# A change to a kernel

A Trainium2 kernel in raw Bass. Each change is traced through the code before it is run; then its result is given, and at the end why.

## The inputs

From the reference program:

~~~python
kernel_name = 'mk_vit_tower_postln_d4_tok_img1024_r4_c03c64'
~~~

The reference program's inputs, by name, type and shape:

~~~text
x: float32 [32, 3, 128, 128]
L0_tok_W: float32 [256, 768]
L0_tok_b: float32 [256]
L0_attn_qkv_w: float32 [768, 256]
L0_attn_q_norm_w: float32 [16]
L0_attn_q_norm_b: float32 [16]
L0_attn_k_norm_w: float32 [16]
L0_attn_k_norm_b: float32 [16]
L0_attn_proj_w: float32 [256, 256]
L0_attn_proj_b: float32 [256]
L0_ffn_norm_scale: float32 [256]
L0_ffn_w_router: float32 [8, 256]
L0_ffn_w_up: float32 [8, 1408, 256]
L0_ffn_w_down: float32 [8, 256, 704]
L1_attn_Wq: float32 [256, 256]
L1_attn_Wk: float32 [256, 256]
L1_attn_Wv: float32 [256, 256]
L1_attn_Wo: float32 [256, 256]
L1_attn_Wbet: float32 [256, 16]
L1_attn_Wf: float32 [256, 16]
L1_attn_norm_w: float32 [256]
L1_ffn_W_r: float32 [256, 256]
L1_ffn_W_k: float32 [256, 256]
L1_ffn_W_v: float32 [256, 256]
L1_ffn_mu_r: float32 [256]
L1_ffn_mu_k: float32 [256]
L2_attn_w_qkv: float32 [768, 256]
L2_attn_w_out: float32 [256, 256]
L2_ffn_controller: float32 [256, 16, 4]
L2_ffn_f1: float32 [256, 16, 4, 64]
L2_ffn_f2: float32 [16, 4, 64, 256]
L2_ffn_bias: float32 [16, 4, 64]
L3_attn_W: float32 [256, 256]
L3_attn_b: float32 [256]
L3_ffn_weight_int8: int8 [256, 256]
L3_ffn_weight_scale: float32 [256, 1]
L3_ffn_bias: float32 [256]
~~~

## The kernel

This version passes the check below. Parts that the changes do not touch are left out, as marked.

~~~python
from contextlib import ExitStack
import concourse.bass as bass
from concourse import mybir
ALU = mybir.AluOpType
ACT = mybir.ActivationFunctionType
AX = mybir.AxisListType
F32 = mybir.dt.float32
BF16 = mybir.dt.bfloat16
I32 = mybir.dt.int32
U32 = mybir.dt.uint32
I8 = mybir.dt.int8
P = 128
# ... lines 13 to 26 left out
E = 8
HID = 704
HIDC = -(-HID // P)
HLAST = HID - (HIDC - 1) * P
SLOTS = 40
USED = 2 * T + E - 1
# ... lines 33 to 38 left out
class Tally:
    def __init__(self, eng, sem, turn=0, per=0):
        self.eng, self.sem, self.base, self.n = eng, sem, turn * per, 0
    def mark(self, ins):
        ins.then_inc(self.sem, 1)
        self.n += 1
    def settle(self):
        self.eng.wait_ge(self.sem, self.base + self.n)
def starts_free(eng, sem, n):
    eng.sem_inc(sem, n)
def bcast(ap, axis, n):
    ap = ap.unsqueeze(axis)
    shape = [int(s) for s in ap.shape]
    shape[axis] = n
    return ap.to_broadcast(shape)
# ... lines 54 to 66 left out
def keep_warm(pe, out, ident, times):
    for _ in range(times):
        pe.matmul(out, ident, ident, start=True, stop=True, skip_group_check=True)
def transposes(pe, out, src, ident, chunks):
    for c in range(chunks):
        ins = pe.transpose(out[:, c, :], src[:, c * P:(c + 1) * P], ident)
    return ins
def attention_pe(pe, sem, turn, p, s, B, ident, ident_bf, mask, maskT, stage):
# ... lines 75 to 80 left out
    if stage in ("scores_a", "scores_b", "shifted_a", "shifted_b"):
        half = stage[-1] == "b"
# ... lines 83 to 89 left out
        for k in range(2):
            r = 2 * half + k
            bank = B[2 * half + k].rearrange("p (c n) -> p c n", c=HC)
            pe.matmul(B[2 * half + k], ident_bf, mask if first else maskT, start=True, stop=False)
# ... lines 94 to 119 left out
def attention_act(act, sem, turn, p, s, B, stage, scale):
# ... lines 121 to 129 left out
    if stage in ("exp_a", "exp_b"):
        half = stage == "exp_b"
        act.wait_ge(sem("shifted_made"), turn * 4 + 2 * half + p + 1)
        pt = s["PT"].rearrange("p (c r) n -> p r c n", r=HR)
        for k in range(2):
            r = 2 * half + k
            ins = act.activation(pt[:, r, :, :], B[r].rearrange("p (c n) -> p c n", c=HC), ACT.Exp, scale=scale)
# ... lines 137 to 143 left out
def attention_dve(dve, sem, turn, p, s, B, tally, stage):
    v = turn * PAIR + p + 1
    if stage == "max":
        neg = heads(s["q_ext"])[:, :, HD].rearrange("p (c r) -> p r c", r=HR)
        for half in range(2):
            dve.wait_ge(sem("scores_made"), turn * 4 + 2 * half + p + 1)
            for k in range(2):
                r = 2 * half + k
                ins = dve.tensor_reduce(neg[:, r, :], B[r].rearrange("p (c n) -> p c n", c=HC), AX.X, ALU.max,
                                        negate=True)
        ins.then_inc(sem("max_in_q"), 1)
    if stage == "divide":
        dve.wait_ge(sem("o_made"), v)
        o = heads(B[1])
        tally.mark(dve.reciprocal(s["den"], o[:, :, HD]))
        tally.settle()
        dve.tensor_tensor(s["o"].rearrange("p (h x) -> p h x", h=HEADS), o[:, :, 0:HD], bcast(s["den"], 2, HD),
# ... lines 161 to 164 left out
def score_matmuls(pe, S, QT, KT, masks=None):
# ... lines 166 to 179 left out
        ins = pe.transpose(out[:, c * P:(c + 1) * P], probs[:, c * P:(c + 1) * P], ident)
# ... lines 181 to 191 left out
        at = slice(i * TOK, (i + 1) * TOK)
# ... lines 193 to 205 left out
def vit_tower(nc, io, out):
    ctx = ExitStack()
    with ctx:
        def sb(name, shape, dt=F32, where=ctx):
            return where.enter_context(nc.sbuf_tensor(name, shape, dt))
        banks = ctx.enter_context(nc.psum_tensor("banks", [P, 8, 512], F32))
        H = sb("H", [P, T, D])
        ident = sb("ident", [P, P])
# ... lines 214 to 216 left out
        const_in = ctx.enter_context(nc.semaphore("routing_in"))
        xn_rows = nc.dram_tensor("xn_rows", (T * P, D), F32).ap()
        token_rows = nc.dram_tensor("token_rows", ((2 * T + USED) * P, D), F32).ap()
# ... lines 220 to 224 left out
        const = routing_constants(nc, ctx)
        which = sb("which", [P, T, 8], U32)
        scores = sb("scores", [P, 2, T, E])
        scores_all, top = scores[:, 0, :, :], scores[:, 1, :, :]
        def fetch_constants(sp):
            for name in const:
                sp.dma_start(const[name][:], io[name]).then_inc(const_in, 16)
        embed_and_first_attention(nc, io, banks, H, ident, minus_half, loaded, scores_all, top, which, xn_rows, fetch_constants,
                                  first_constants)
        vit_rest(nc, io, banks, H, ident, ident_bf, minus_half, const, const_in, scores_all, top, which, gate, xn_rows,
                 token_rows, scores)
def rsqrt_pool(pool, sem_in, value, ap, half, sem_out):
    pool.wait_ge(sem_in, value)
    pool.tensor_tensor(ap, ap, half, ALU.pow).then_inc(sem_out, 1)
def embed_and_first_attention(nc, io, banks, H, ident, minus_half, loaded, scores_all, top, which, xn_rows, fetch_constants, first_constants):
    with ExitStack() as ctx:
        def sb(name, shape, dt=F32):
            return ctx.enter_context(nc.sbuf_tensor(name, shape, dt))
        sem = Sems(nc, ctx, "a")
# ... lines 244 to 254 left out
        w_router = sb("w_router", [P, DC, E])
# ... lines 256 to 282 left out
        S = banks[:, 0:4, :]
        PTB = banks[:, 0:2, :].rearrange("p b n -> p (b n)")
        O = banks[:, 2, :]
        ROUTED = banks[:, 2, 3 * P:3 * P + T * E]
        OT = banks[:, 3, D:2 * D]
        X = banks[:, 4, 0:D]
# ... lines 289 to 307 left out
        with nc.Block() as block:
# ... lines 309 to 353 left out
            def _(pe):
                def embed(t, chunks):
                    for c in chunks:
                        ins = pe.matmul(X, patches[t % SLOTS_IN][:, c, :], w_tok[:, c, :], start=(c == 0),
# ... lines 358 to 414 left out
                def route_scores(t):
# ... lines 416 to 418 left out
                    for c in range(DC):
                        ins = pe.matmul(ROUTED[:, t * E:(t + 1) * E], xnT[:, c, :], w_router[:, c, :], start=(c == 0),
# ... lines 421 to 445 left out
                def warm(bank, times):
                    def step(t):
                        keep_warm(pe, banks[:, bank, 0:P], ident[:, :], times.get(t, 0))
# ... lines 449 to 456 left out
            def _(act):
# ... lines 458 to 470 left out
                def exponent(t):
                    act.wait_ge(sem("shifted"), t + 1)
                    act.activation(probs[:, :], probs[:, :], ACT.Exp, scale=HD ** -0.5).then_inc(sem("probs"), 1)
                def head_guess(t):
# ... lines 475 to 477 left out
                    act.activation(log_var[:, :], hs[:, :], ACT.Ln, bias=head_eps[:, :], scale=1.0 / HD
                                   ).then_inc(sem("head_log"), 1)
                    act.wait_ge(sem("head_log"), t + 1)
                    act.activation(guess[:, :], log_var[:, :], ACT.Exp, scale=-0.5).then_inc(sem("head_guess"), 1)
# ... lines 482 to 498 left out
                def copy_qk(t):
                    act.wait_ge(sem("qkT_made"), t + 1)
                    act.activation(QT[:, :, :], halves(QKT[:, 0:D]), ACT.Identity, bias=head_w[:, 1:2],
                                   scale=head_w[:, 0:1]).then_inc(sem("qT_copied"), 1)
                    for e in range(2):
                        ins = act.activation(KT[:, :, :, e, :].rearrange("p c i k -> p (c i) k"),
                                             QKT[:, D:2 * D].rearrange("p (c k) -> p c k", k=TOK), ACT.Identity,
                                             bias=k_cols[:, 1, e:e + 1], scale=k_cols[:, 0, e:e + 1])
                    ins.then_inc(sem("kT_copied"), 1)
                def rms(t):
# ... lines 509 to 511 left out
                    act.activation(sq2[:, :], H[:, t, :], ACT.Square, accum_out=ss[:, :]).then_inc(sem("rms_sum"), 1)
# ... lines 513 to 518 left out
            def _(dve):
                def embedded(t):
                    dve.wait_ge(sem("embedded"), t + 1)
                    dve.tensor_tensor(H[:, t, :], X, b_tok[:, :], ALU.add).then_inc(sem("h_made"), 1)
# ... lines 523 to 532 left out
                def shift(t):
                    dve.wait_ge(sem("scored"), t + 1)
                    dve.tensor_reduce(by_head(neg[:, :]), scores_view(S), AX.X, ALU.max, negate=True
# ... lines 536 to 539 left out
                    dve.tensor_tensor(by_head_key(probs[:, :]), scores_view(S), bcast(by_head(neg[:, :]), 3, TOK),
                                      ALU.add).then_inc(sem("shifted"), 1)
                def head_sums(t):
# ... lines 543 to 545 left out
                    dve.tensor_reduce(hs[:, :], per_head(sq[:, :]), AX.X, ALU.add).then_inc(sem("head_sum"), 1)
# ... lines 547 to 551 left out
                def normed(t):
                    dve.wait_ge(sem("ln_rstd"), t + 1)
                    dve.tensor_scalar(H[:, t, :], r[:, :], agg[:, 0:1], agg[:, 1:2], ALU.subtract, ALU.mult
                                      ).then_inc(sem("ln_done"), 1)
                def scale_heads(t):
# ... lines 557 to 568 left out
                    dve.tensor_tensor(per_head(qk[:, :]), per_head(QK), bcast(rstd[:, :], 2, HD), ALU.mult
# ... lines 570 to 576 left out
                    dve.tensor_scalar(ss[:, :], ss[:, :], 1.0 / D, 1e-6, ALU.mult, ALU.add).then_inc(sem("rms_ready"), 1)
                def divide(t):
                    dve.wait_ge(sem("o_made"), t + 1)
                    dve.reciprocal(den[:, :], out_view(O)[:, :, HD]).then_inc(sem("den"), 1)
                    dve.wait_ge(sem("den"), t + 1)
                    if t:
                        dve.wait_ge(sem("oT_made"), t)
                    dve.tensor_tensor(per_head(o[:, :]), out_view(O)[:, :, 0:HD], bcast(den[:, :], 2, HD), ALU.mult
                                      ).then_inc(sem("o_divided"), 1)
                def scaled(t):
                    dve.wait_ge(sem("rms_rstd"), t + 1)
                    dve.scalar_tensor_tensor(out=xn_all[:, t, :], in0=H[:, t, :], scalar=ss[:, :], in1=rms_w[:, :],
                                             op0=ALU.mult, op1=ALU.mult).then_inc(sem("xn_made"), 1)
                def keep_scores(lo, hi):
                    dve.wait_ge(sem("routed"), hi)
                    dve.tensor_copy(scores_all[:, lo:hi, :].rearrange("p t e -> p (t e)"), ROUTED[:, lo * E:hi * E]
                                    ).then_inc(sem("scores_kept"), 1)
                    dve.wait_ge(sem("scores_kept"), 1 if hi < T else 2)
                    for t in range(lo, hi):
                        ins = dve.max(top[:, t, :], scores_all[:, t, :])
                    ins.then_inc(sem("tops"), 1)
                    dve.wait_ge(sem("tops"), 1 if hi < T else 2)
                    for t in range(lo, hi):
                        ins = dve.max_index(which[:, t, :], top[:, t, :], scores_all[:, t, :])
                    ins.then_inc(sem("choices"), 1)
                def first_scores(t):
                    if t == T - 1:
                        keep_scores(0, T - 2)
                dve.memset(minus_half[:, :], -0.5).then_inc(sem("half_set"), 1)
                dve.memset(head_eps[:, :], 1e-5).then_inc(sem("eps_set"), 1)
                for b in VB:
                    dve.memset(b[:], 0.0).then_inc(sem("VB_zero"), 1)
                dve.wait_ge(sem("VB_zero"), 2)
                for i, b in enumerate(VB):
                    for e in range(2):
                        ins = dve.memset(b[e * TOK:(e + 1) * TOK, :, :, e, HD], 1.0)
                ins.then_inc(sem("VB_cleared"), 1)
                dve.wait_ge(sem("second_weights"), 16 * len(second))
                heads = w_qkv[:, :, 0:2 * D].rearrange("p c (h x) -> p c h x", x=HD)
                dve.tensor_reduce(w_mean[:, :, :], heads, AX.X, ALU.add).then_inc(sem("w_sums"), 1)
                dve.wait_ge(sem("w_sums"), 1)
                dve.tensor_scalar(w_mean[:, :, :], w_mean[:, :, :], 1.0 / HD, None, ALU.mult).then_inc(sem("w_means"), 1)
                dve.wait_ge(sem("w_means"), 1)
                for c in range(DC):
                    ins = dve.tensor_tensor(heads[:, c, :, :], heads[:, c, :, :], bcast(w_mean[:, c, :], 2, HD),
                                            ALU.subtract)
                ins.then_inc(sem("weights_centred"), 1)
                dve.tensor_scalar(k_cols[:, 0, :], parity[:, :], head_w[:, 2:3], None, ALU.mult)
                dve.wait_ge(sem("k_bias_made"), 1)
                dve.tensor_scalar(k_cols[:, 1, :], parity[:, :], QKT[:, 0:1], None, ALU.mult).then_inc(sem("k_cols"), 1)
                dve.wait_ge(sem("first_weights"), 16 * len(first))
                dve.wait_ge(sem("third_weights"), 16 * len(third))
                ticks([(0, embedded), (2, add), (1, shift), (0, head_sums), (2, normed), (0, scale_heads), (1, copy_PT),
                       (2, rms), (1, divide), (1, first_scores), (2, scaled)])
                keep_scores(T - 2, T)
DEEP = 3
ROWS = 4
# ... lines 634 to 639 stand in the diff
    def sb(name, shape, dt=F32):
        return ctx.enter_context(nc.sbuf_tensor(name, shape, dt))
    return {"ramp": sb("ramp", [P, E]), "before": sb("before", [P, P], BF16), "ones": sb("ones", [P, P], BF16),
            "keep": sb("keep", [P, E * T]), "keep_e": sb("keep_e", [P, E]), "full": sb("full", [P, T]),
            "tile_no": sb("tile_no", [P, SLOTS]), "row_no": sb("row_no", [P, P]),
            "slot_start": sb("slot_start", [P, USED]), "pair_start": sb("pair_start", [P, PAIRS]),
            "lane": sb("lane", [P, 1]), "dump": sb("dump", [P, USED])}
def expert_layer(nc, ctx, sem, io, banks, ident, const, const_in, scores_all, top, which, gate, xn_rows, token_rows,
                 early_loads):
    def sb(name, shape, dt=F32):
        return ctx.enter_context(nc.sbuf_tensor(name, shape, dt))
    w_up = [sb(f"w_up{p}", [P, DC, 2 * HID]) for p in range(DEEP)]
    w_down = [sb(f"w_down{p}", [P, HIDC, D]) for p in range(DEEP)]
    rows = [sb(f"rows{p}", [P, D]) for p in range(ROWS)]
    rowsT = [sb(f"rowsT{p}", [P, DC, P]) for p in range(2)]
    silu = [sb(f"silu{p}", [P, HIDC, P]) for p in range(2)]
    hT = [sb(f"hT{p}", [P, HIDC, P]) for p in range(2)]
    res = [sb(f"res{p}", [P, D]) for p in range(KEPT)]
    which_f = sb("which_f", [P, T, 2])
    hot = sb("hot", [P, 2, T, E])
    both = sb("both", [P, T, E], BF16)
    shifted = sb("shifted", [P, T, E])
    total = sb("total", [P, T])
    tiles_before = sb("tiles_before", [P, E, T])
    per_tile = sb("per_tile", [P, E, T])
    cmp = sb("cmp", [P, E, T])
    need, ends, first = (sb(n, [P, E]) for n in ("need", "ends", "first"))
    where = sb("where", [P, T, E])
    picked = sb("picked", [P, 2, T, E])
    slot = sb("slot", [P, PAIRS])
    slot_at = sb("slot_at", [P, PAIRS])
    row = sb("row", [P, PAIRS])
    past = sb("past", [P, SLOTS, E])
    tile_f = sb("tile_f", [P, SLOTS])
    tile_at = sb("tile_at", [P, SLOTS], I32)
    row_hot = sb("row_hot", [P, PAIRS, P], BF16)
# ... lines 676 to 681 stand in the diff
    NAMES = banks[:, 6, 0:USED]
    UP = [banks[:, 3 * p:3 * p + 3, :].rearrange("p b n -> p (b n)")[:, 0:2 * HID] for p in range(2)]
    Y = banks[:, 6, 0:D]
    XT = banks[:, 7, 0:D]
    FULL = HIDC - 1
    def sync(sp):
        sp.wait_ge(sem("tile_at"), 1)
        for j in range(USED):
            p = j % DEEP
            e = sp.value_load(tile_at[0:1, j:j + 1], min_val=0, max_val=E - 1)
            if j == 1:
                sp.wait_ge(sem("rows0"), 16)
            if j >= DEEP:
                sp.wait_ge(sem("up_made"), j - DEEP + 1)
            sp.dma_start(w_up[p][:, :, :], io["up_w"][:, bass.ds(e, 1), :, :].rearrange("p e c n -> p (e c) n")
                         ).then_inc(sem(f"up_in{p}"), 16)
            if j == 8:
                early_loads(sp)
    def gpsimd(pool):
        def fetch_down(j):
            p = j % DEEP
            e = pool.value_load(tile_at[0:1, j:j + 1], min_val=0, max_val=E - 1)
            if j >= DEEP:
                pool.wait_ge(sem("y_made"), j - DEEP + 1)
            pool.dma_start(w_down[p][:, :, :],
                           io["down_w"][:, bass.ds(e, 1), :, :].rearrange("p e c n -> p (e c) n")
                           ).then_inc(sem(f"down_in{p}"), 16)
        def gather(j):
            if j >= ROWS:
                pool.wait_ge(sem("rowsT_made"), j - ROWS + 1)
            pool.indirect_dma_start(
                out=rows[j % ROWS][:, :], out_offset=None, in_=xn_rows,
                in_offset=bass.IndirectOffsetOnAxis(ap=source[:, j:j + 1].bitcast(U32), axis=0)
            ).then_inc(sem(f"rows{j % ROWS}"), 16)
        def send(j):
            pool.wait_ge(sem("y_copied"), j + 1)
            pool.indirect_dma_start(
                out=token_rows, out_offset=bass.IndirectOffsetOnAxis(ap=target[:, j:j + 1].bitcast(U32), axis=0),
# ... lines 720 to 726 stand in the diff
        gather(1)
        fetch_down(1)
        gather(2)
        fetch_down(2)
        gather(3)
        pool.wait_ge(sem("target"), 1)
        for j in range(DEEP, USED):
            fetch_down(j)
            if j + 1 < USED:
                gather(j + 1)
            send(j - DEEP)
        for j in range(USED - DEEP, USED):
            send(j)
    def all_sent(eng):
        for p in range(KEPT):
            eng.wait_ge(sem(f"sent{p}"), 16 * len(range(p, USED, KEPT)))
    def tensor(pe):
        def turn_rows(j):
            pe.wait_ge(sem(f"rows{j % ROWS}"), 16 * (j // ROWS) + 16)
            if j:
                pe.wait_ge(sem("rowsT_copied"), j)
            transposes(pe, XT.rearrange("p (c n) -> p c n", c=DC), rows[j % ROWS], ident[:, :], DC
                       ).then_inc(sem("rowsT_made"), 1)
        def up(j):
            w, x, out = w_up[j % DEEP], rowsT[j % 2], UP[j % 2]
            pe.wait_ge(sem(f"up_in{j % DEEP}"), 16 * (j // DEEP) + 16)
            pe.wait_ge(sem("rowsT_copied"), j + 1)
            if j >= 2:
                pe.wait_ge(sem("h_made"), j - 1)
            for m in range(2 * FULL + 1):
                for c in range(DC):
                    ins = pe.matmul(out[:, m * P:(m + 1) * P], w[:, c, m * P:(m + 1) * P], x[:, c, :],
                                    start=(c == 0), stop=(c == 1))
                if m == 3:
                    ins.then_inc(sem("gate_made"), 1)
                if m == 7:
                    ins.then_inc(sem("tail_made"), 1)
            ins.then_inc(sem("up_made"), 1)
        def down(j):
            pe.wait_ge(sem(f"down_in{j % DEEP}"), 16 * (j // DEEP) + 16)
            pe.wait_ge(sem("h_made"), j + 1)
            if j:
                pe.wait_ge(sem("y_copied"), j)
            for c in range(HIDC):
                ins = pe.matmul(Y, hT[j % 2][:, c, :], w_down[j % DEEP][:, c, :], start=(c == 0), stop=(c == FULL))
            ins.then_inc(sem("y_made"), 1)
        pe.wait_ge(const_in, 16 * len(const))
        pe.wait_ge(sem("both_hot"), 1)
        m = both[:, :, :].rearrange("p t e -> p (t e)")
        pe.matmul(rank_bank, const["before"][:, :], m, start=True, stop=True)
        pe.matmul(total_bank, const["ones"][:, :], m, start=True, stop=True).then_inc(sem("ranks"), 1)
# ... lines 778 to 789 stand in the diff
        pe.wait_ge(sem("h_padded"), 2)
        for j in range(USED):
            if j + 2 < USED:
                turn_rows(j + 2)
            if j + 1 < USED:
                up(j + 1)
            down(j)
    def scalar(act):
        def copy_rows(j):
            act.wait_ge(sem("rowsT_made"), j + 1)
            if j >= 2:
                act.wait_ge(sem("up_made"), j - 1)
            act.copy(rowsT[j % 2][:, :, :].rearrange("p c n -> p (c n)"), XT).then_inc(sem("rowsT_copied"), 1)
        def gate_values(j):
            out, s = UP[j % 2], silu[j % 2]
            act.wait_ge(sem("gate_made"), j + 1)
            if j >= 2:
                act.wait_ge(sem("h_made"), j - 1)
            act.activation(s[:, 0:4, :].rearrange("p c n -> p (c n)"), out[:, 0:4 * P], ACT.Silu)
            act.wait_ge(sem("tail_made"), j + 1)
            act.activation(s[:, 4, :], out[:, 4 * P:5 * P], ACT.Silu)
            act.activation(s[0:HLAST, 5, :], out[HLAST:P, 5 * P:6 * P], ACT.Silu).then_inc(sem("silu"), 1)
        act.wait_ge(sem("scores_shifted"), 1)
        act.activation(shifted[:, :, :], shifted[:, :, :], ACT.Exp).then_inc(sem("scores_exp"), 1)
# ... lines 814 to 822 stand in the diff
        gate_values(0)
        for j in range(USED):
            if j + 2 < USED:
                copy_rows(j + 2)
            if j + 1 < USED:
                gate_values(j + 1)
    def choose_slots(dve, tally):
        tally.mark(dve.tensor_copy(which_f[:, :, :], which[:, :, 0:2]))
        tally.settle()
        dve.wait_ge(const_in, 16 * len(const))
        for k in range(2):
            tally.mark(dve.tensor_tensor(hot[:, k, :, :], bcast(const["ramp"][:, :], 1, T), bcast(which_f[:, :, k], 2, E),
                                         ALU.is_equal))
        tally.settle()
        dve.tensor_tensor(both[:, :, :], hot[:, 0, :, :], hot[:, 1, :, :], ALU.add).then_inc(sem("both_hot"), 1)
        dve.tensor_tensor(shifted[:, :, :], scores_all[:, :, :], bcast(top[:, :, 0], 2, E), ALU.subtract
                          ).then_inc(sem("scores_shifted"), 1)
        dve.tensor_tensor(gate[:, 1, :], top[:, :, 1], top[:, :, 0], ALU.subtract).then_inc(sem("tops_shifted"), 1)
        dve.wait_ge(sem("ranks"), 1)
        tally.mark(dve.tensor_copy(per_tile[:, :, :], total_bank.rearrange("p (t e) -> p e t", e=E)))
        tally.settle()
        tally.mark(dve.tensor_tensor_scan(tiles_before[:, :, :].rearrange("p e t -> p (e t)"), const["keep"][:, :],
                                          per_tile[:, :, :].rearrange("p e t -> p (e t)"), 0.0, ALU.mult, ALU.add))
        tally.settle()
        tally.mark(dve.tensor_tensor(cmp[:, :, :], bcast(tiles_before[:, :, T - 1], 2, T),
                                     bcast(const["full"][:, :], 1, E), ALU.is_gt))
        tally.settle()
# ... lines 850 to 857 stand in the diff
        tally.settle()
        tally.mark(dve.tensor_scalar(first[:, :], first[:, :], float(P), -MIDDLE, ALU.mult, ALU.add))
        tally.settle()
        tally.mark(dve.tensor_tensor(where[:, :, :], where[:, :, :], bcast(first[:, :], 1, T), ALU.add))
        tally.settle()
        for k in range(2):
            tally.mark(dve.tensor_tensor(picked[:, k, :, :], hot[:, k, :, :], where[:, :, :], ALU.mult))
# ... lines 865 to 889 stand in the diff
        dve.wait_ge(sem("names"), 1)
        tally.mark(dve.tensor_scalar(source[:, :], NAMES, float(T * P - 1), None, ALU.add))
        tally.settle()
        dve.tensor_scalar(source[:, :], source[:, :], T * P - 1, None, ALU.bitwise_and).then_inc(sem("source"), 1)
        tally.mark(dve.tensor_scalar(empty[:, :], NAMES, 0.0, None, ALU.is_equal))
        tally.settle()
        tally.mark(dve.tensor_tensor(empty[:, :], empty[:, :], const["dump"][:, :], ALU.mult))
        tally.settle()
        dve.scalar_tensor_tensor(out=target[:, :], in0=NAMES, scalar=-1.0, in1=empty[:, :], op0=ALU.add, op1=ALU.add
                                 ).then_inc(sem("target"), 1)
    def weigh_choices(dve, tally):
        dve.wait_ge(sem("scores_exp"), 1)
        dve.wait_ge(sem("tops_exp"), 1)
        tally.mark(dve.tensor_reduce(total[:, :], shifted[:, :, :], AX.X, ALU.add))
        tally.settle()
        tally.mark(dve.tensor_scalar(total[:, :], total[:, :], 2.0, None, ALU.mult))
        tally.settle()
        tally.mark(dve.reciprocal(gate[:, 0, :], total[:, :]))
        tally.settle()
        tally.mark(dve.tensor_tensor(gate[:, 1, :], gate[:, 1, :], gate[:, 0, :], ALU.mult))
        tally.settle()
    def vector(dve):
        def hidden(j):
            out, s, h = UP[j % 2], silu[j % 2], hT[j % 2]
            dve.wait_ge(sem("silu"), j + 1)
            if j >= 2:
                dve.wait_ge(sem("y_made"), j - 1)
            dve.tensor_tensor(h[0:HLAST, 5, :], out[0:HLAST, 5 * P:6 * P], s[0:HLAST, 5, :], ALU.mult)
            dve.tensor_tensor(h[:, 4, :], out[:, 6 * P:7 * P], s[:, 4, :], ALU.mult)
            dve.wait_ge(sem("up_made"), j + 1)
            dve.tensor_tensor(h[:, 0:4, :].rearrange("p c n -> p (c n)"), out[:, 7 * P:11 * P],
                              s[:, 0:4, :].rearrange("p c n -> p (c n)"), ALU.mult).then_inc(sem("h_made"), 1)
        def result(j):
            dve.wait_ge(sem("y_made"), j + 1)
            if j >= KEPT:
                dve.wait_ge(sem(f"sent{j % KEPT}"), 16 * (j // KEPT))
            dve.tensor_copy(res[j % KEPT][:, :], Y).then_inc(sem("y_copied"), 1)
        tally = Tally(dve, sem("dve_route"))
        choose_slots(dve, tally)
        name_rows(dve, tally)
        weigh_choices(dve, tally)
        hidden(0)
        for j in range(USED):
            if j + 1 < USED:
                hidden(j + 1)
            result(j)
    return {"sync": sync, "gpsimd": gpsimd, "tensor": tensor, "scalar": scalar, "vector": vector, "all_sent": all_sent}
EARLY = 3
def vit_rest(nc, io, banks, H, ident, ident_bf, minus_half, const, const_in, scores_all, top, which, gate, xn_rows,
             token_rows, spare):
    chains = {n: nc.dram_tensor(f"chains_{n}", (CG, P, HD * TOK), F32).ap() for n in "qkvo"}
    rates = nc.dram_tensor("rates", (CG, IMAGES // CG, HEADS, 2, TOK), F32).ap()
    inter = nc.dram_tensor("inter", (T * GPT, ME, D), F32).ap()
    with ExitStack() as ctx:
        def sb(name, shape, dt=F32):
            return ctx.enter_context(nc.sbuf_tensor(name, shape, dt))
        sem = Sems(nc, ctx, "f")
        for name in ([f"stored_o{g}" for g in range(CG)] + [f"o_in{p}" for p in range(SLOTS_IN)]
# ... lines 948 to 980 left out
        with ExitStack() as work:
# ... lines 982 to 984 left out
            with ExitStack() as buffers:
                experts = expert_layer(nc, buffers, work_sem, io, banks, ident, const, const_in, scores_all, top, which, gate,
# ... lines 987 to 1041 left out
def delta_front_buffers(nc, ctx):
    def sb(name, shape, dt=F32):
        return ctx.enter_context(nc.sbuf_tensor(name, shape, dt))
# ... lines 1045 to 1050 left out
def delta_chain_buffers(nc, ctx):
    def sb(name, shape, dt=F32):
        return ctx.enter_context(nc.sbuf_tensor(name, shape, dt))
# ... lines 1054 to 1060 left out
def delta_layer(nc, sem, io, banks, H, ident, minus_half, token_rows, gate, chains, rates, front, chain, all_sent,
# ... lines 1062 to 1097 left out
    S = [state(0), state(2)]
# ... lines 1099 to 1110 left out
    def store_made(queue, g, m):
        queue.wait_ge(sem(f"made{m}"), g + 1)
        half = m % 2
        queue.dma_start(outs[m // 2][g, half * 8:half * 8 + 8, :, :, :].rearrange("h d b t -> (h d) b t"),
# ... lines 1115 to 1176 left out
    def tensor(pe):
# ... lines 1178 to 1225 left out
        def sum_pair(n, half):
            if half == 0:
# ... lines 1228 to 1231 left out
            for k in range(HD // 2 * half, HD // 2 * (half + 1)):
                ins = pe.matmul(o_sum[n % 2].rearrange("p (n s) -> p n s", s=2), ident[:, :],
                                products[:, n % 2, :, k, :], start=(k == 0), stop=(k == HD - 1))
            if half:
# ... lines 1236 to 1245 left out
        keep_warm(pe, banks[:, 7, 0:P], ident[:, :], 42)
# ... lines 1247 to 1301 left out
    def scalar(act):
        def norm(t):
            act.wait_ge(sem("ln_shift"), t + 1)
            act.activation(H[:, t, :], H[:, t, :], ACT.Identity, bias=shift[:, t:t + 1],
                           scale=agg[:, t, 1:2]).then_inc(sem("ln_done"), 1)
# ... lines 1307 to 1329 left out
        def rates_of(g):
# ... lines 1331 to 1333 left out
            act.activation(rate_made[:, :], rate_bank(), ACT.Tanh, scale=0.5).then_inc(sem("rate_made"), 1)
# ... lines 1335 to 1342 left out
        def scaled_values(t, dst):
            for g in range(CG):
                ins = act.activation(dst[:, g, :], v[:, g, :, t], ACT.Copy, scale=rn[:, g, t:t + 1])
# ... lines 1346 to 1351 left out
        def fade(t, h):
# ... lines 1353 to 1356 left out
            for g in (2 * h, 2 * h + 1):
                ins = act.activation(S[t % 2][:, g, :, :].rearrange("p v k -> p (v k)"),
                                     S[(t + 1) % 2][:, g, :, :].rearrange("p v k -> p (v k)"), ACT.Copy,
                                     scale=rate[:, g, 1, t:t + 1])
# ... lines 1361 to 1370 left out
        def mean_out(n):
            act.wait_ge(sem("o_summed"), n + 1)
            act.activation(n2[:, :, CUTS[n]:CUTS[n + 1]], o_n2(n), ACT.Identity, scale=1.0 / HD, bias=small[:, 0:1]
                           ).then_inc(sem("on_mean"), 1)
        def guess(at, n):
            act.activation(rn[:, :, at], n2[:, :, at], ACT.Ln).then_inc(sem("on_log"), 1)
            act.wait_ge(sem("on_log"), n)
            act.activation(rn[:, :, at], rn[:, :, at], ACT.Exp, scale=-0.5).then_inc(sem("on_guess"), 1)
# ... lines 1379 to 1482 left out
    def vector(dve):
# ... lines 1484 to 1498 left out
        def newton(x, y, z):
            once.mark(dve.tensor_tensor(z, y, y, ALU.mult))
            once.settle()
            once.mark(dve.scalar_tensor_tensor(out=z, in0=z, scalar=-0.5, in1=x, op0=ALU.mult, op1=ALU.mult))
            once.settle()
            once.mark(dve.scalar_tensor_tensor(out=y, in0=z, scalar=1.5, in1=y, op0=ALU.add, op1=ALU.mult))
            once.settle()
        def sum_keys(g):
            dve.wait_ge(sem("k_squared"), g + 1)
            dve.tensor_reduce(n2[:, g, :], o[:, g, :, :].rearrange("p d t -> p t d"), AX.X, ALU.add
                              ).then_inc(sem("keys_summed"), 1)
            dve.wait_ge(sem("keys_summed"), g + 1)
            once.mark(dve.tensor_scalar(n2[:, g, :], n2[:, g, :], 1e-12, None, ALU.add))
            once.settle()
            x, y = n2[:, g, :].bitcast(I32), rn[:, g, :].bitcast(I32)
            once.mark(dve.tensor_scalar(y, x, 1, None, ALU.logical_shift_right))
            once.settle()
            once.mark(dve.tensor_scalar(y, y, -1.0, float(0x5F3759DF), ALU.mult, ALU.add))
            once.settle()
            for _ in range(3):
                newton(n2[:, g, :], rn[:, g, :], tmp[:, g, :])
        def scale_keys(g):
            dve.wait_ge(sem(f"rates{g}"), 16)
            once.mark(dve.tensor_scalar(rate[:, g, 1, :], rate[:, g, 1, :], 0.5, 0.5, ALU.mult, ALU.add))
            by_rate = f[:, 0, g % 2, :]
            once.settle()
            once.mark(dve.scalar_tensor_tensor(out=by_rate, in0=rn[:, g, :], scalar=-1.0, in1=rate[:, g, 1, :],
                                               op0=ALU.mult, op1=ALU.mult))
            once.settle()
# ... lines 1528 to 1530 left out
            once.mark(dve.tensor_tensor(link[:, g, :], by_rate, rn[:, g, :], ALU.mult))
            once.settle()
            once.mark(dve.tensor_tensor(by_rate[:, 1:], link[:, g, 1:], rate[:, g, 1, 0:TOK - 1], ALU.mult))
            once.settle()
        def make_ka(g, a, b):
            once.mark(dve.tensor_tensor(ka[:, a:b, g, :].rearrange("p t d -> p d t"), k[:, g, :, a:b],
                                        bcast(f[:, 0, g % 2, a:b], 1, HD), ALU.mult))
# ... lines 1538 to 1545 left out
        def read_keys(t):
            if t >= 3:
                dve.wait_ge(sem("u_made"), t - 2)
            for h in range(2):
                dve.wait_ge(sem(f"state{h}"), t - 1)
                dve.tensor_tensor(prod[t % 2][:, halves[h], :, 0:HD], S[t % 2][:, halves[h], :, :],
                                  bcast(ka[:, t, halves[h], :], 2, HD), ALU.mult).then_inc(sem(f"prod_made{h}"), 1)
        def read_queries(j):
# ... lines 1554 to 1557 left out
            dve.tensor_tensor(products[:, n % 2, 0:DIRECT * HD, :, j % 2].rearrange("p (g v) k -> p g v k", g=DIRECT),
                              S[j % 2][:, 0:DIRECT, :, :], bcast(qt[:, j, 0:DIRECT, :], 2, HD), ALU.mult
                              ).then_inc(sem("q_made"), 1)
        def read_last(j):
# ... lines 1562 to 1564 left out
            once.mark(dve.tensor_tensor(prod[j % 2][:, :, :, 0:HD], S[j % 2], bcast(qt[:, j, :, :], 2, HD), ALU.mult))
            once.settle()
            dve.tensor_reduce(o[:, :, :, j], prod[j % 2][:, :, :, 0:HD], AX.X, ALU.add).then_inc(sem("last_o"), 1)
        dve.wait_ge(sem("values_placed"), 1)
        dve.wait_ge(sem("corrected"), 1)
        dve.tensor_reduce(u[1], prod[1][:, :, :, HD:ROW], AX.X, ALU.add).then_inc(sem("u_made"), 1)
        make_ka(CG - 1, FIRST_KEYS, TOK)
        once.settle()
        for t in range(2, TOK):
# ... lines 1574 to 1583 left out
            dve.tensor_reduce(u[t % 2], prod[t % 2], AX.X, ALU.add).then_inc(sem("u_made"), 1)
# ... lines 1585 to 1588 left out
        for n, (a, b) in enumerate(LASTS):
            dve.wait_ge(sem("last_squared"), n + 1)
            once.mark(dve.tensor_reduce(n2[:, :, a:b], last_squares[n].rearrange("p g d t -> p g t d"), AX.X, ALU.add))
        once.settle()
        ends = n2[:, :, summed_late]
        dve.tensor_scalar(ends, ends, 1.0 / HD, 1e-6, ALU.mult, ALU.add).then_inc(sem("on_x"), 1)
# ... lines 1595 to 1597 left out
        for g in range(CG):
            dve.tensor_tensor(o[:, g, :, :], o[:, g, :, :], bcast(rn[:, g, :], 1, HD), ALU.mult
                              ).then_inc(sem(f"normed_o{g}"), 1)
    def gpsimd(pool):
# ... lines 1602 to 1614 left out
        def read_copy(j):
# ... lines 1616 to 1619 left out
            pool.tensor_tensor(products[:, n % 2, DIRECT * HD:CG * HD, :, j % 2], Sc[j % 2],
                               bcast(qt[:, j, DIRECT, :], 1, HD), ALU.mult).then_inc(sem("q_copy_made"), 1)
# ... lines 1622 to 1636 left out
        def correct(t):
            pool.tensor_tensor(prod[t % 2][:, :, :, HD], u[(t + 1) % 2], bcast(link[:, :, t], 2, HD), ALU.mult
                               ).then_inc(sem("corrected"), 1)
        def make_outer(t):
            pool.tensor_tensor(outer[t % 2], bcast(kt[:, t, :, :], 2, HD), bcast(u[t % 2], 3, HD), ALU.mult
# ... lines 1642 to 1675 left out
    views, at = {}, 0
# ... lines 1677 to 1700 left out
def middle_layers(nc, io, banks, H, ident, ident_bf, minus_half, keep, perm_t, sel, weights, next_o, o_in, fetch_more):
    with ExitStack() as ctx:
        def sb(name, shape, dt=F32):
            return ctx.enter_context(nc.sbuf_tensor(name, shape, dt))
        sem = Sems(nc, ctx, "b")
# ... lines 1706 to 1733 left out
        S = banks[:, 0:4, :]
# ... lines 1735 to 1757 left out
        with nc.Block() as block:
# ... lines 1759 to 1766 left out
            def _(pool):
                def difference(t):
# ... lines 1769 to 1773 left out
                    pool.tensor_tensor(diff[:, :, :, :].rearrange("p c i t -> p (c i) t"), now, old, ALU.subtract
# ... lines 1775 to 1788 left out
            def _(pe):
# ... lines 1790 to 1891 left out
                def warm(bank, times):
                    def step(t):
                        keep_warm(pe, banks[:, bank, 0:P], ident[:, :], times.get(t, 0))
                    return step
                end = T - 1
                keep_warm(pe, banks[:, 0, 0:P], ident[:, :], 3)
# ... lines 1898 to 1902 left out
            def _(act):
# ... lines 1904 to 1914 left out
                def gates(t):
# ... lines 1916 to 1919 left out
                    act.activation(kr[:, :, :], halves(K), ACT.Relu).then_inc(sem("k_relu"), 1)
                    act.activation(gate[:, :], R, ACT.Tanh, scale=0.5).then_inc(sem("r_gate"), 1)
# ... lines 1922 to 1926 left out
                def exponent(t):
                    act.wait_ge(sem("shifted"), t + 1)
                    act.activation(probs[:, :], probs[:, :], ACT.Exp, scale=HD ** -0.5).then_inc(sem("probs"), 1)
# ... lines 1930 to 1941 left out
                def copy_qk(t):
# ... lines 1943 to 1946 left out
                    for e in range(2):
                        ins = act.activation(KT[:, :, :, e, :].rearrange("p c i k -> p (c i) k"),
                                             QKT[:, D:2 * D].rearrange("p (c k) -> p c k", k=TOK), ACT.Copy,
                                             scale=parity[:, e:e + 1])
# ... lines 1951 to 1969 left out
            def _(dve):
# ... lines 1971 to 1978 left out
                def normed(n, dst, r, t):
                    dve.wait_ge(sem(f"ln{n}_rstd"), t + 1)
                    dve.tensor_scalar(dst, r[:, :], agg[n][:, 0:1], agg[n][:, 1:2], ALU.subtract, ALU.mult
# ... lines 1982 to 1996 left out
                def shift(t):
                    dve.wait_ge(sem("scored"), t + 1)
                    dve.tensor_reduce(by_head(neg[:, :]), scores_view(S), AX.X, ALU.max, negate=True
# ... lines 2000 to 2003 left out
                    dve.tensor_tensor(by_head_key(probs[:, :]), scores_view(S), bcast(by_head(neg[:, :]), 3, TOK),
# ... lines 2005 to 2013 left out
                def permutation(t):
# ... lines 2015 to 2017 left out
                    dve.tensor_reduce(best[:, :], logits[:, :].rearrange("p (g t) -> p g t", t=GROUP), AX.X, ALU.max
                                      ).then_inc(sem("best"), 1)
                    dve.wait_ge(sem("best"), t + 1)
                    dve.tensor_tensor(perm_t[:, t, :].rearrange("p (g t) -> p g t", t=GROUP),
                                      logits[:, :].rearrange("p (g t) -> p g t", t=GROUP),
                                      bcast(best[:, :], 2, GROUP), ALU.is_equal).then_inc(sem("perm"), 1)
# ... lines 2024 to 2040 left out
                def divide(t):
# ... lines 2042 to 2046 left out
                    dve.tensor_tensor(per_head(o[:, :]), out_view(O)[:, :, 0:HD], bcast(den[:, :], 2, HD), ALU.mult
                                      ).then_inc(sem("o_divided"), 1)
                def spread_perm(t):
# ... lines 2050 to 2052 left out
                    dve.tensor_tensor(spread[t % 2][:, :, :], bcast(PERM[:, 0:ME], 1, 4), bcast(in_quad[:, :], 2, ME),
# ... lines 2054 to 2061 left out
def last_layers(nc, io, banks, H, ident, ident_bf, minus_half, sel, perm_t, f1, f2, f_in, inter, res, spare):
    with ExitStack() as ctx:
        def sb(name, shape, dt=F32):
            return ctx.enter_context(nc.sbuf_tensor(name, shape, dt))
        sem = Sems(nc, ctx, "z")
# ... lines 2067 to 2083 left out
        scale = sb("scale_q", [P, 1])
# ... lines 2085 to 2088 left out
        bias = sb("bias_q", [P, DC])
# ... lines 2090 to 2095 left out
        weights = [(w_lam, "lam_w"), (b_lam, "lam_b"), (w8, "int8_w"), (w_scale, "int8_scale"), (bias, "int8_b")]
# ... lines 2097 to 2122 left out
        with nc.Block() as block:
# ... lines 2124 to 2157 left out
            def _(pe):
# ... lines 2159 to 2247 left out
                keep_warm(pe, banks[:, 0, 0:P], ident[:, :], 42)
# ... lines 2249 to 2254 left out
            def _(act):
                def relu(q):
# ... lines 2257 to 2259 left out
                    for j in range(2):
                        ins = act.activation(inner[q % 2][:, j, :], banks[:, q % 2, j * P:(j + 1) * P], ACT.Relu,
                                             bias=mote_bias[:, 2 * q + j:2 * q + j + 1])
# ... lines 2263 to 2270 left out
                def normed(n, dst, r, t):
                    act.wait_ge(sem(f"ln{n}_shift"), t + 1)
                    act.activation(dst, r, ACT.Identity, bias=shift[n][t % 2][:, :],
                                   scale=agg[n][t % 2][:, 1:2]).then_inc(sem(f"ln{n}_done"), 1)
# ... lines 2275 to 2284 left out
                def gate(t):
# ... lines 2286 to 2288 left out
                    for m in range(DC):
                        ins = act.activation(lam[t % 2][:, m, :, 1:TOK + 1], spread(lam_bank(t)[:, m * P:(m + 1) * P]),
                                             ACT.Sigmoid, bias=b_lam[:, m:m + 1])
# ... lines 2292 to 2299 left out
                def dequantize(t):
# ... lines 2301 to 2303 left out
                    for m in range(DC):
                        ins = act.activation(vT[t % 2][:, m, :], lam_bank(t)[:, m * P:(m + 1) * P], ACT.Identity,
                                             bias=bias[:, m:m + 1], scale=w_scale[:, m:m + 1])
                    ins.then_inc(sem("dequantized"), 1)
                def odd_third_norm(t):
                    if t % 2:
# ... lines 2310 to 2312 left out
                        act.activation(res_q[1], r3[1][:, :], ACT.Identity, bias=shift[3][1][:, :],
                                       scale=agg[3][1][:, 1:2]).then_inc(sem("third1"), 1)
# ... lines 2315 to 2327 left out
            def _(pool):
# ... lines 2329 to 2341 left out
                def steps_of_x(t):
# ... lines 2343 to 2346 left out
                    pool.tensor_tensor(segments(y[t % 2])[:, :, 1:TOK + 1], x_now[:, :, 0:TOK], x_now[:, :, 1:TOK + 1],
                                       ALU.subtract).then_inc(sem("stepped"), 1)
                def third_norm(t):
# ... lines 2350 to 2358 left out
                    pool.tensor_scalar(res_q[t % 2][:, :], r3[t % 2][:, :], agg[3][t % 2][:, 0:1],
                                       agg[3][t % 2][:, 1:2], ALU.subtract, ALU.mult).then_inc(sem("third0"), 1)
# ... lines 2361 to 2369 left out
            def _(dve):
# ... lines 2371 to 2403 left out
                def row_largest(t):
                    dve.wait_ge(sem("ln2_done"), t + 1)
                    dve.tensor_reduce(largest[:, t:t + 1], H[:, t, :], AX.X, ALU.max, apply_absolute_value=True
                                      ).then_inc(sem("largest"), 1)
                def quantize(t):
# ... lines 2409 to 2413 left out
                    dve.tensor_scalar(qb[t % 2][:, :], qf[t % 2][:, :], MAGIC, 127.0, ALU.subtract, ALU.min
# ... lines 2415 to 2426 left out
                dve.tensor_reduce(top[:, :], largest[:, :], AX.X, ALU.max).then_inc(sem("row_top"), 1)
                dve.wait_ge(sem("tops"), 1)
                dve.tensor_reduce(scale[:, :], banks[:, 2, 0:P], AX.X, ALU.max).then_inc(sem("largest_of_all"), 1)
                dve.wait_ge(sem("largest_of_all"), 1)
                dve.tensor_scalar(scale[:, :], scale[:, :], 1.0 / 127.0, 1e-5, ALU.mult, ALU.max
                                  ).then_inc(sem("scale"), 1)
                dve.wait_ge(sem("scale"), 1)
                dve.reciprocal(inv[:, :], scale[:, :]).then_inc(sem("inv"), 1)
                dve.wait_ge(sem("weights"), 16 * len(weights))
                dve.tensor_scalar(w_scale[:, :], w_scale[:, :], scale[:, 0:1], None, ALU.mult
# ... lines 2437 to 2445 left out
def laid_out_more(inputs, a, rows, wide, tok):
# ... lines 2447 to 2450 left out
    up = up.transpose(2, 0, 1).reshape(DC, P, E, 2 * HID).transpose(1, 2, 0, 3)
    down = np.pad(a("L0_ffn_w_down").transpose(2, 0, 1), ((0, HIDC * P - HID), (0, 0), (0, 0)))
    down = down.reshape(HIDC, P, E, D).transpose(1, 2, 0, 3)
# ... lines 2454 to 2464 left out
    same = (tok[:, None] // TOK == tok[None, :] // TOK).astype(np.float32)
# ... lines 2466 to 2469 left out
    keep = np.tile(np.arange(T) > 0, E)
    return {
# ... lines 2472 to 2479 left out
        "ramp": line(np.arange(E)),
# ... lines 2481 to 2483 left out
        "keep_e": line(np.ones(E)),
        "full": line(P * np.arange(T)),
        "row_no": line(np.arange(P)),
        "slot_start": line(P * np.arange(USED)),
        "pair_start": line(P * np.arange(2 * T)),
        "lane": (tok[:, None] + 1).astype(np.float32),
        "dump": (2 * T * P + 1 + np.arange(USED)[None, :] * P + tok[:, None]).astype(np.float32),
        "tile_no": line(np.arange(SLOTS)),
# ... lines 2492 to 2561 left out
~~~

## The check

Each version is built for the chip and then run in the instruction-level simulator with its race detector on. The run must end, and the outputs must be finite and agree with the reference within bounds. A version can fail by a data race, a semaphore race, a deadlock, NaN or inf, wrong values, a read of memory that it has not written, or a refusal by the build. The simulator fills memory that was never written with NaN and refuses most reads of bytes that still belong to an earlier tile.

## Change 1, to the kernel above

~~~diff
--- before.py
+++ after.py
@@ -634,6 +634,7 @@
 KEPT = 8
 PAIRS = 2 * T
 LOT = PAIRS // 4
+ACT_LOT = 3
 MIDDLE = P / 2 - 0.5
 WHOLE = 1.5 * 2.0 ** 23 * P
 def routing_constants(nc, ctx):
@@ -676,6 +677,7 @@
     slot_hot = sb("slot_hot", [P, PAIRS, USED], BF16)
     named = sb("named", [P, 2, PAIRS, USED], BF16)
     empty = sb("empty", [P, USED])
+    distance = silu[0][:, :, :].rearrange("p c n -> p (c n)").bitcast(BF16)[:, 0:LOT * P].rearrange("p (i r) -> p i r", r=P)
     source = sb("source", [P, USED], I32)
     target = sb("target", [P, USED], I32)
     rank_bank, total_bank = banks[:, 0, 0:T * E], banks[:, 1, 0:T * E]
@@ -720,7 +722,10 @@
                 in_=res[j % KEPT][:, :], in_offset=None).then_inc(sem(f"sent{j % KEPT}"), 16)
         for p in range(2):
             pool.memset(hT[p][HLAST:P, FULL, :], 0.0).then_inc(sem("h_padded"), 1)
-        pool.wait_ge(sem("tile_at"), 1)
+        pool.wait_ge(sem("h_padded"), 2)
+        pool.wait_ge(const_in, 16 * len(const))
+        choose_experts(pool)
+        name_pairs(pool)
         fetch_down(0)
         pool.wait_ge(sem("source"), 1)
         gather(0)
@@ -778,12 +783,15 @@
         pe.wait_ge(sem("pair_named"), 1)
         pe.wait_ge(sem("lane_named"), 1)
         for i in range(PAIRS):
-            if i % LOT == 0:
+            if i == ACT_LOT * LOT:
+                pe.wait_ge(sem("act_row_hot"), 1)
+            elif i % LOT == 0:
                 pe.wait_ge(sem("row_hot"), i // LOT + 1)
             for n in range(2):
                 ins = pe.matmul(NAMES, row_hot[:, i, :], named[:, n, i, :], start=(i == 0 and n == 0),
                                 stop=(i == PAIRS - 1 and n == 1))
         ins.then_inc(sem("names"), 1)
+        keep_warm(pe, banks[:, 2, 0:P], ident[:, :], 8)
         turn_rows(0)
         turn_rows(1)
         up(0)
@@ -814,9 +822,17 @@
         act.wait_ge(sem("tops_shifted"), 1)
         act.activation(gate[:, 1, :], gate[:, 1, :], ACT.Exp).then_inc(sem("tops_exp"), 1)
         act.wait_ge(const_in, 16 * len(const))
+        act.wait_ge(sem("row"), 1)
+        for i in range(LOT):
+            ins = act.activation(distance[:, i, :], const["row_no"][:, :], ACT.Square, scale=-1.0,
+                                 bias=row[:, ACT_LOT * LOT + i:ACT_LOT * LOT + i + 1])
+        ins.then_inc(sem("distance"), 1)
         act.wait_ge(sem("slot_hot"), 1)
         act.activation(named[:, 1, :, :], slot_hot[:, :, :], ACT.Copy, scale=const["lane"][:, 0:1]
                        ).then_inc(sem("lane_named"), 1)
+        act.wait_ge(sem("distance"), 1)
+        act.activation(row_hot[:, ACT_LOT * LOT:PAIRS, :], distance[:, :, :], ACT.Relu, scale=-1.0, bias=1.0
+                       ).then_inc(sem("act_row_hot"), 1)
         act.preload_act_table_set("silu_and_others")
         copy_rows(0)
         copy_rows(1)
@@ -850,8 +866,9 @@
         tally.mark(dve.tensor_reduce(need[:, :], cmp[:, :, :], AX.X, ALU.add))
         tally.mark(dve.tensor_tensor(tiles_before[:, :, :], tiles_before[:, :, :], per_tile[:, :, :], ALU.subtract))
         tally.settle()
-        tally.mark(dve.tensor_tensor_scan(ends[:, :], const["keep_e"][:, :], need[:, :], 0.0, ALU.mult, ALU.add))
-        tally.settle()
+        dve.tensor_tensor_scan(ends[:, :], const["keep_e"][:, :], need[:, :], 0.0, ALU.mult, ALU.add
+                               ).then_inc(sem("ends"), 1)
+        dve.wait_ge(sem("ends"), 1)
         tally.mark(dve.tensor_tensor(first[:, :], ends[:, :], need[:, :], ALU.subtract))
         tally.mark(dve.tensor_tensor(where[:, :, :], rank_bank.rearrange("p (t e) -> p t e", e=E),
                                      tiles_before[:, :, :].rearrange("p e t -> p t e"), ALU.add))
@@ -865,25 +882,32 @@
         tally.settle()
         tally.mark(dve.tensor_reduce(slot[:, :].rearrange("p (k t) -> p k t", k=2), picked[:, :, :, :], AX.X, ALU.add))
         tally.settle()
-    def choose_experts(dve, tally):
-        tally.mark(dve.tensor_tensor(past[:, :, :], bcast(const["tile_no"][:, :], 2, E), bcast(ends[:, :], 1, SLOTS),
-                                     ALU.is_ge))
-        tally.settle()
-        tally.mark(dve.tensor_reduce(tile_f[:, :], past[:, :, :], AX.X, ALU.add))
-        tally.settle()
-        dve.tensor_scalar(tile_at[:, :], tile_f[:, :], float(E - 1), None, ALU.min).then_inc(sem("tile_at"), 1)
+    def choose_experts(pool):
+        pool.wait_ge(sem("ends"), 1)
+        pool.tensor_tensor(past[:, :, :], bcast(const["tile_no"][:, :], 2, E), bcast(ends[:, :], 1, SLOTS), ALU.subtract
+                           ).then_inc(sem("past"), 1)
+        pool.wait_ge(sem("past"), 1)
+        pool.tensor_scalar(past[:, :, :], past[:, :, :], -1.0, 0.0, ALU.max, ALU.min).then_inc(sem("past"), 1)
+        for n, half in enumerate((4, 2, 1)):
+            pool.wait_ge(sem("past"), n + 2)
+            pool.tensor_tensor(past[:, :, 0:half], past[:, :, 0:half], past[:, :, half:2 * half], ALU.add
+                               ).then_inc(sem("past"), 1)
+        pool.wait_ge(sem("past"), 5)
+        pool.tensor_scalar(tile_at[:, :], past[:, :, 0], float(E), float(E - 1), ALU.add, ALU.min).then_inc(sem("tile_at"), 1)
+        pool.wait_ge(sem("tile_at"), 1)
+    def name_pairs(pool):
+        pool.wait_ge(sem("slot_hot"), 1)
+        pool.tensor_tensor(named[:, 0, :, :], slot_hot[:, :, :], bcast(const["pair_start"][:, :], 2, USED), ALU.mult
+                           ).then_inc(sem("pair_named"), 1)
     def name_rows(dve, tally):
         tally.mark(dve.tensor_scalar(slot_at[:, :], slot[:, :], WHOLE, WHOLE, ALU.add, ALU.subtract))
         tally.settle()
-        tally.mark(dve.scalar_tensor_tensor(out=row[:, :], in0=slot[:, :], scalar=MIDDLE, in1=slot_at[:, :], op0=ALU.add,
-                                            op1=ALU.subtract))
+        dve.scalar_tensor_tensor(out=row[:, :], in0=slot[:, :], scalar=MIDDLE, in1=slot_at[:, :], op0=ALU.add,
+                                 op1=ALU.subtract).then_inc(sem("row"), 1)
         dve.tensor_tensor(slot_hot[:, :, :], bcast(const["slot_start"][:, :], 1, PAIRS), bcast(slot_at[:, :], 2, USED),
                           ALU.is_equal).then_inc(sem("slot_hot"), 1)
-        choose_experts(dve, tally)
-        dve.wait_ge(sem("slot_hot"), 1)
-        dve.tensor_tensor(named[:, 0, :, :], slot_hot[:, :, :], bcast(const["pair_start"][:, :], 2, USED), ALU.mult
-                          ).then_inc(sem("pair_named"), 1)
-        for i in range(4):
+        dve.wait_ge(sem("row"), 1)
+        for i in range(ACT_LOT):
             at = slice(i * LOT, (i + 1) * LOT)
             dve.tensor_tensor(row_hot[:, at, :], bcast(const["row_no"][:, :], 1, LOT), bcast(row[:, at], 2, P),
                               ALU.is_equal).then_inc(sem("row_hot"), 1)
~~~

### Trace

1. Hunks in order.
   - `ACT_LOT = 3`.
   - `distance`, a BF16 view of `silu[0]`.
   - Pool: a wait on `h_padded`, a wait on `const_in`, then `choose_experts(pool)` and `name_pairs(pool)`. These replace its wait on `tile_at`.
   - PE: `act_row_hot` replaces the fourth `row_hot` wait, and eight `keep_warm` matmuls go into bank 2.
   - ACT: `LOT` Square activations into `distance`, then one Relu into the last lot of `row_hot`.
   - DVE: the scan increments `ends` instead of the tally.
   - `choose_experts` moves to Pool with new arithmetic and semaphore `past`.
   - `named[:, 0]` is made on Pool.
   - DVE: `row` gets its own semaphore, and the `row_hot` loop shrinks to three lots.

2. Sizes. `ROUTED` is `banks[:, 2, 3 * P:3 * P + T * E]`, which has to fit 512 columns, so T is at most 16. `SLOTS = 40` with `USED = 2 * T + E - 1` fits T=16 (39). Then PAIRS is 32 and LOT is 8. HIDC is ceil(704/128) = 6, so `silu[0]` holds 768 fp32 per partition, which is 1536 BF16. `distance` takes 8*128 = 1024 of them, in range. The view splits a contiguous row, so `(i r)` with r=128 is legal.

3. Does the view collide with another user of `silu[0]`? The first real writer is `gate_values(0)` on ACT, behind `act.wait_ge(sem("gate_made"), j + 1)`. PE raises `gate_made` in `up(0)`, which follows the NAMES matmuls, and PE waited for `act_row_hot` at i=24. That increment sits on the Relu that reads `distance`. Relu completion therefore precedes the overwrite. The first reader on DVE waits for `silu`, which is later still.

4. Is `distance` complete when the Relu reads it? Eight Squares write it and the last carries `.then_inc(sem("distance"), 1)`. ACT's queue is strict FIFO according to the Trainium skill's TensorE page, and the disjoint writes precede the last. The Relu has `act.wait_ge(sem("distance"), 1)` directly before it. Its only neighbour in between writes `named[:, 1]`, which is unrelated.

5. Are the Square operands ready? `const["row_no"]` is covered by `act.wait_ge(const_in, 16 * len(const))`. The bias columns are `row[:, 24+i]` for i=0..7, that is 24..31 of 32. `row` is written on DVE with `.then_inc(sem("row"), 1)`, and ACT waits for 1.

6. Does the arithmetic reproduce equality? Square gives (row - row_no)^2. The DVE lots still compare `row` with `row_no` by `is_equal`, so `row` is an exact integer in a working version. A match gives 0. A mismatch gives at least 1, and BF16 rounding of up to 127^2 = 16129 never brings a value below 1. Relu(1 - d) gives 1 for d=0, 0 for d=1 and 0 for larger d. The last lot equals the old one-hot values, exact in BF16.

7. Are the activations legal? Square takes scale -1.0 and a [128,1] bias. Relu takes a numeric bias 1.0; the ScalarE page of the Trainium skill allows immediates or [128,1] operands for scale and bias. How the builder materialises 1.0 is not printed; the `head_eps` buffer exists for 1e-5, a different value, so a small doubt stays. Relu and Copy are in every table set, and no exotic function is added. `preload_act_table_set` still comes after these.

8. Pool chain, semaphore `past`. The subtract makes 1. The wait is for 1 and the clamp makes 2. For n=0 the wait is 2 and the value becomes 3. For n=1 the wait is 3 and it becomes 4. For n=2 the wait is 4 and it becomes 5. The last wait is 5. Only Pool increments it, one at a time, each behind its own wait, so no other increment can satisfy a wait.

9. Values: tile_no - ends is an integer. `max` with -1 and then `min` with 0 gives -1 where tile_no < ends, else 0. Folding [0:4]+[4:8], [0:2]+[2:4], [0]+[1] leaves minus the number of experts not yet passed. Adding 8 gives the number passed, and `min` with 7 matches the old result. With ends=[5,9,...] and tile 6, seven entries are -1, so -7+8=1, as the old count gives. Conversion to I32 is of whole numbers. In-place reads and writes within one fold touch the same elements or disjoint ones.

10. Readers of `tile_at`: SP waits for 1 before `value_load`. Pool waits for 1 at the end of `choose_experts`, before `fetch_down(0)`. One increment, one writer.

11. `ends` is written by the DVE scan. DVE waits for 1 before `first`, and Pool waits for 1 before its subtract. Nothing printed writes `ends` again. The tally loses one mark and one settle together, and `Tally` counts `self.n`, so later settles stay consistent.

12. `name_pairs` reads `slot_hot` behind its semaphore and `pair_start` behind Pool's `const_in` wait. The operands are all in SBUF, which GpSimd may access. The values 128*i with i up to 31 are exact in BF16. PE still waits for `pair_named` 1. The dropped DVE wait on `slot_hot` only served the product that moved.

13. Did the removed `choose_experts` on DVE also order `row`? Its settles covered the old mark on `row`. Now `dve.wait_ge(sem("row"), 1)` stands before the loop, which closes the read of `row[:, at]`. `slot_at` is settled before `slot_hot`.

14. PE waits in the NAMES loop: i=0 waits `row_hot` 1, i=8 waits 2, i=16 waits 3, i=24 waits `act_row_hot` 1. DVE raises `row_hot` exactly three times. All 32 row blocks have a writer: 0..23 DVE, 24..31 ACT.

15. Can the engines block each other? Pool waits for `ends` and `slot_hot` from DVE. DVE reaches those after `ranks` from PE, which needs only `const_in` and `both_hot`. DVE next waits for `names`; PE needs `pair_named` (Pool), `lane_named` and `act_row_hot` (ACT). ACT waits only for scores, tops, `row` and `slot_hot`, all DVE increments made before DVE waits for `names`. Pool then waits for `source`, after `names`. No cycle. `h_padded` reaches 2 from Pool's own memsets.

16. `keep_warm` writes bank 2, columns 0..127, with start and stop. `rank_bank` is in bank 0, `total_bank` in bank 1, NAMES in bank 6. DVE reads NAMES meanwhile, in another bank. UP[0] covers banks 0 to 2, but its first matmuls come later on PE with start=(c==0), and MATMULs complete in program order. The first readers of UP[0] wait for `gate_made`. No engine in the printed expert layer reads bank 2 at this point.

17. Late overwrites: `early_loads` runs at j==8 after `up_made` 6, while the new ACT and Pool reads of constants all precede `names` and hence `up(0)`. Its destinations are left out, but the order covers any of them.

18. Weighing: no fault is established. The riskiest new access is `distance` over `silu[0]`; it is closed by `act.wait_ge(sem("gate_made"), j + 1)` together with the `act_row_hot` wait on PE. What remains is the builder's handling of `bias=1.0` and the size-changing bitcast, plus five more semaphores whose total cannot be formed. The forecast is a pass.

Verdict before the run: it passes the check (chance of passing: 88 in 100).

### Result

The version passed the check. It also gave the right result on a Trainium2 chip.

## Why change 1 passed

A near version failed with a data race:

~~~text
RaceCondition: Serialization hazard (Pool instruction with Q7 core 0 writing SBUF partitions 64-79 then Pool instruction with Q7 core 4 writing SBUF partitions 64-79): the earlier instruction is Pool instruction #62 and engine Pool is only synchronized with Pool instructions through #60 when the current instruction issues; two Q7 cores both reading, or both writing, the same 16 SBUF partitions at the same time can corrupt data and hang the Pool engine (seen on trn2 hardware). Make the Pool engine wait for the earlier instruction's completion before it issues the current one.
Earlier instruction:
[cut]
~~~

From that version to this one:

~~~diff
--- before.py
+++ after.py
@@ -723,4 +723,5 @@
         for p in range(2):
             pool.memset(hT[p][HLAST:P, FULL, :], 0.0).then_inc(sem("h_padded"), 1)
+        pool.wait_ge(sem("h_padded"), 2)
         pool.wait_ge(const_in, 16 * len(const))
         choose_experts(pool)
~~~

`HLAST = HID - (HIDC - 1) * P` is 704 - 640 = 64, so the two Pool memsets of `hT[p][HLAST:P, FULL, :]` start at partition 64. Q7 cores are counted from the operand's start partition, so core 0 writes 64-79 there. The first instruction of `choose_experts` writes `past[:, :, :]` from partition 0, where core 4 writes 64-79.

The message states the rule: two Q7 cores both writing, or both reading, the same 16 partitions at once can corrupt data and hang Pool. Pool must wait for the earlier instruction to complete. The bytes need not overlap: `hT` and `past` are different tensors. The Trainium skill's GPSIMD page agrees that consecutive Pool instructions are no barrier between cores.

`pool.wait_ge(sem("h_padded"), 2)` closes this. Each memset adds 1, so 2 means both are complete. The near version differs only by that line, and its message names core 0 and then core 4 on 64-79, likely the second memset and the subtract into `past`. Its remaining waits there, `const_in` and `ends`, come from DMAs and from DVE work, and nothing printed makes either depend on the memsets. In the kernel before the change no Pool compute instruction is printed between the memsets and the descriptor work, so this pair did not exist. The near version on a chip is not run.

The trace in hindsight. No step decided the real case: the core overlap was never examined. Step 1 lists the `h_padded` wait, and step 15 uses it only against deadlock ("from Pool's own memsets"). Step 18 ranks `distance` over `silu[0]` as riskiest. That reuse is sound, but the near version failed elsewhere.

Step 15 is false in "ACT waits only for scores, tops, `row` and `slot_hot`, all DVE increments". ACT also waits for `const_in`, raised by DMAs, and for `distance`, raised by its own last Square. The conclusion of no cycle stands.

Step 2 takes T=16 from bounds, since the line that sets T is left out. The pass settles the doubts over `bias=1.0`, the bitcast and the five added semaphores.

To carry over. When Pool compute instructions are added after one whose operand starts at a nonzero partition, map each operand's Q7 cores from its own start and check for a completion wait wherever different cores meet on the same 16 partitions, even in different tensors.
